# A change to a kernel

A Trainium2 kernel in raw Bass. Each change is traced through the code before it is run; then its result is given, and at the end why.

## The inputs

From the reference program:

~~~python
kernel_name = 'mk_conv_seq_d1_conv_nchw128_f72050'
_drawn_inputs = setup_inputs
def setup_inputs(seed: int = 0):
    np.random.seed(seed)
    _w = jnp.asarray
    def _rec_inputs():
        import jax
        import jax.numpy as jnp
        _gk = jax.random.key(seed)
        x = -0.0003957 + 1 * jax.random.normal(jax.random.fold_in(_gk, 1), (32, 128, 56, 56), jnp.float32)
        return x
    x = _rec_inputs()
    def _L0_conv_setup():
        import jax, jax.numpy as jnp
        import numpy as np
        WL_W = 8
        WL_A = 8
        EPS = 1e-05
        def _quant_ste(x, bits):
            n = float(2 ** (bits - 1) - 1)
            s = jnp.max(jnp.abs(x)) + 1e-12
            xq = jnp.round(x / s * n) / n * s
            return x + jax.lax.stop_gradient(xq - x)
        def _qconv(x, w):
            xq = _quant_ste(x, WL_A)
            wq = _quant_ste(w, WL_W)
            return jax.lax.conv_general_dilated(xq, wq, window_strides=(1, 1), padding=((1, 1), (1, 1)), dimension_numbers=('NCHW', 'OIHW', 'NCHW'))
        def _bn(x, gamma, beta):
            mean = jnp.mean(x, axis=(0, 2, 3), keepdims=True)
            var = jnp.var(x, axis=(0, 2, 3), keepdims=True)
            xn = (x - mean) * jax.lax.rsqrt(var + EPS)
            return xn * gamma[None, :, None, None] + beta[None, :, None, None]
        key = jax.random.key(seed)
        ks = jax.random.split(key, 3)
        B, C, H, W = (32, 128, 56, 56)
        return {'x': jax.random.normal(ks[0], (B, C, H, W), dtype=jnp.float32), 'w1': jax.random.normal(ks[1], (C, C, 3, 3), dtype=jnp.float32) * 0.05, 'gamma1': jnp.ones((C,), dtype=jnp.float32), 'beta1': jnp.zeros((C,), dtype=jnp.float32), 'w2': jax.random.normal(ks[2], (C, C, 3, 3), dtype=jnp.float32) * 0.05, 'gamma2': jnp.ones((C,), dtype=jnp.float32), 'beta2': jnp.zeros((C,), dtype=jnp.float32)}
    _L0_conv_all = _L0_conv_setup()
    _L0_conv_in = {k: v for k, v in _L0_conv_all.items() if k in ('w1', 'gamma1', 'beta1', 'w2', 'gamma2', 'beta2', )}
    del _L0_conv_all
    return {
        "x": x,
        "L0_conv_w1": _L0_conv_in["w1"],
        "L0_conv_gamma1": _L0_conv_in["gamma1"],
        "L0_conv_beta1": _L0_conv_in["beta1"],
        "L0_conv_w2": _L0_conv_in["w2"],
        "L0_conv_gamma2": _L0_conv_in["gamma2"],
        "L0_conv_beta2": _L0_conv_in["beta2"],
    }
def setup_inputs(seed=0):
    import zlib
    import numpy as np
    out = dict(_drawn_inputs(seed))
    spreads = {'L0_conv_gamma1': (1.0, 0.2),
     'L0_conv_beta1': (0.0, 0.1),
     'L0_conv_gamma2': (1.0, 0.2),
     'L0_conv_beta2': (0.0, 0.1)}
    factors = {}
    for name, (base, spread) in spreads.items():
        noise = np.random.default_rng([zlib.crc32(name.encode()), seed]).standard_normal(out[name].shape)
        drawn = base * np.exp(spread * noise) if base else spread * noise
        out[name] = jnp.asarray(drawn.astype(out[name].dtype))
    for name, factor in factors.items():
        out[name] = (out[name] * factor).astype(out[name].dtype)
    return out
~~~

## The kernel

This version passes the check below.

~~~python
from contextlib import ExitStack
import numpy as np
import concourse.bass as bass
from concourse import mybir
ALU = mybir.AluOpType
ACT = mybir.ActivationFunctionType
AX = mybir.AxisListType
F32 = mybir.dt.float32
BF16 = mybir.dt.bfloat16
RMAX = bass.bass_isa.ReduceOp.max
P = 128
LEVELS = 127.0
MAGIC = 12582912.0
TINY = 1e-12
EPS = 1e-5
G = 8
XS = 4
ROWS = 8
def conv_bn_block(nc, x, w1, gamma1, beta1, w2, gamma2, beta2, out):
    B, C, H, W = x.shape
    assert C == P and w1.shape == (P, P, 3, 3) and B % 8 == 0 and H % ROWS == 0
    HW = H * W
    CH = H // ROWS
    CN = ROWS * W
    NG = B // G
    TAPS = 9
    HP, WP = H + 2, W + 2
    BD, AD = 6, 2
    KEPT = NG - 1
    GA, GB, GC, GD = 0, KEPT, 2 * KEPT, 3 * KEPT
    x_d = x.rearrange("b c h w -> c b (h w)")
    w1_d, w2_d = (w.rearrange("o c h w -> o (c h w)") for w in (w1, w2))
    out_d = out.rearrange("b c h w -> c b (h w)")
    y1_d = nc.dram_tensor("y1_spill", (P, B, HW), F32, kind="Internal").ap()
    y2_d = nc.dram_tensor("y2_spill", (P, B, HW), F32, kind="Internal").ap()
    with ExitStack() as ctx:
        def sb(name, shape, dt):
            return ctx.enter_context(nc.sbuf_tensor(name, shape, dt))
        def sem(name):
            return ctx.enter_context(nc.semaphore(name))
        ring = sb("ring", [P, G, HW], F32)
        x_ring = sb("x_ring", [P, XS, HW], F32)
        quant = sb("quant", [P, 2, HP, WP], BF16)
        w_raw = sb("w_raw", [P, 2, P * TAPS], F32)
        w_q = sb("w_q", [P, 2, P * TAPS], BF16)
        w_t = sb("w_t", [P, 2, TAPS, P], BF16)
        ident = sb("ident", [P, P], BF16)
        stats = sb("stats", [P, G, CH, BD], F32)
        found = sb("found", [P, G, AD + 1], F32)
        moments = sb("moments", [P, B, AD + 1], F32)
        spread = sb("spread", [P, BD], F32)
        total = sb("total", [P, AD], F32)
        x_found = sb("x_found", [P, G], F32)
        x_max = sb("x_max", [P, B], F32)
        par = sb("par", [P, 4], F32)
        magic = sb("magic", [P, 1], F32)
        w_part = sb("w_part", [P, 2], F32)
        x_part = sb("x_part", [P, 1], F32)
        z_part = sb("z_part", [P, 1], F32)
        w_range = sb("w_range", [P, 2], F32)
        x_range = sb("x_range", [P, 1], F32)
        z_range = sb("z_range", [P, 1], F32)
        w_steps = sb("w_steps", [P, 2], F32)
        x_steps = sb("x_steps", [P, 1], F32)
        sink = sb("sink", [P, 1], F32)
        names = ("ge_zero", "sign1", "gamma1_abs", "within", "var", "unit", "var_eps", "root", "r", "rr", "scale1",
                 "shift1", "scale2", "shift2", "offset", "top", "z_steps", "z_scale", "z_bias")
        numbers = sb("numbers", [P, len(names)], F32)
        def v(name):
            k = names.index(name)
            return numbers[:, k:k + 1]
        bank = [ctx.enter_context(nc.psum_tensor(f"bank{c}", [P, 512], F32)) for c in range(CH)]
        loaded = [sem(f"loaded{j}") for j in range(G)]
        x_loaded = [sem(f"x_loaded{j}") for j in range(XS)]
        stored = [sem(f"stored{j}") for j in range(G)]
        w_loaded = sem("w_loaded")
        par_loaded = sem("par_loaded")
        ident_zero = sem("ident_zero")
        ident_ready = sem("ident_ready")
        const_ready = sem("const_ready")
        range_found = sem("range_found")
        part_max = sem("part_max")
        all_max = sem("all_max")
        w_rate = sem("w_rate")
        w_scaled = sem("w_scaled")
        w_rounded = sem("w_rounded")
        w_copied = sem("w_copied")
        rate_ready = sem("rate_ready")
        scaled = sem("scaled")
        q_ready = sem("q_ready")
        chunk_ready = sem("chunk_ready")
        evicted = sem("evicted")
        sum_done = sem("sum_done")
        relu_done = sem("relu_done")
        step = sem("step")
        var_ready = sem("var_ready")
        root = sem("root")
        aggregated = sem("aggregated")
        item_counted = sem("item_counted")
        kept = sem("kept")
        max_found = sem("max_found")
        block = ctx.enter_context(nc.Block())
        def first_image(group):
            return (group % NG) * G
        def load_target(group):
            return (group + 1) * 16
        @block.sync
        def _(sp):
            def load(src, group, j):
                sp.dma_start(ring[:, j:j + 1, :],
                             src[:, bass.ds(first_image(group) + j, 1), :]).then_inc(loaded[j], 16)
            for j in range(G):
                load(x_d, 0, j)
            with sp.Fori(1, NG) as i:
                for j in range(G):
                    sp.wait_ge(range_found, (i - 1) * G + j + 1)
                    load(x_d, i, j)
            def spill_and_load(n, first_group, dst, src):
                with sp.Fori(0, KEPT) as i:
                    for j in range(G):
                        item = n * B + i * G + j
                        sp.wait_ge(evicted, CH + (item + 1) * CH)
                        sp.dma_start(dst[:, bass.ds(first_image(first_group + i) + j, 1), :],
                                     ring[:, j:j + 1, :]).then_inc(stored[j], 16)
                        sp.wait_ge(item_counted, item + 1)
                        if n == 0:
                            sp.wait_ge(max_found, item + 1)
                        sp.wait_ge(stored[j], (n * KEPT + i + 1) * 16)
                        load(src, first_group + i + 1, j)
            spill_and_load(0, GB, y1_d, x_d)
            spill_and_load(1, GC, y2_d, y1_d)
            def identity(i, j, k):
                sp.dma_start(x_ring[:, k:k + 1, :],
                             x_d[:, bass.ds(first_image(GD + i) + j, 1), :]).then_inc(x_loaded[k], 16)
            def next_identity(i, j):
                sp.wait_ge(sum_done, i * G + j + 1)
                if j < G - XS:
                    identity(i, j + XS, j)
                else:
                    identity(i + 1, j + XS - G, j - (G - XS))
            for j in range(XS):
                identity(0, j, j)
            with sp.Fori(0, NG - 1) as i:
                for j in range(G):
                    next_identity(i, j)
                    sp.wait_ge(stored[j], (2 * KEPT + i + 1) * 16)
                    load(y2_d, GD + i + 1, j)
            for j in range(G - XS):
                next_identity(NG - 1, j)
            for j in range(G):
                sp.wait_ge(stored[j], (2 * KEPT + NG) * 16)
        @block.gpsimd
        def _(pool):
            nc.gpsimd.memset(ident[:], 0.0).then_inc(ident_zero, 1)
            pool.wait_ge(ident_zero, 1)
            nc.gpsimd.affine_select(out=ident[:], in_=ident[:], compare_op=ALU.not_equal, fill=1.0, base=0,
                                    pattern=[[-1, P]], channel_multiplier=1).then_inc(ident_ready, 1)
            pool.wait_ge(part_max, 1)
            nc.gpsimd.partition_all_reduce(w_range[:], w_part[:], P, RMAX).then_inc(all_max, 1)
            pool.wait_ge(part_max, 2)
            nc.gpsimd.partition_all_reduce(x_range[:], x_part[:], P, RMAX).then_inc(all_max, 1)
            pool.wait_ge(part_max, 3)
            nc.gpsimd.partition_all_reduce(z_range[:], z_part[:], P, RMAX).then_inc(all_max, 1)
        @block.tensor
        def _(pe):
            pe.wait_ge(ident_ready, 1)
            for n in range(2):
                pe.wait_ge(w_rounded, n + 1)
                taps = w_q[:, n, :].rearrange("p (c t) -> p t c", t=TAPS)
                for t in range(TAPS):
                    turned = bank[2 * n + t // 8][:].bitcast(BF16)
                    mm = pe.transpose(turned[:, (t % 8) * P:(t % 8 + 1) * P], taps[:, t, :], ident[:])
                mm.then_inc(chunk_ready, 1)
            def convolve(n):
                with pe.Fori(0, B // 2) as i:
                    for j in range(2):
                        item = n * B + i * 2 + j
                        pe.wait_ge(q_ready, item + 1)
                        for c in range(CH):
                            pe.wait_ge(evicted, item * CH + c + 1)
                            for t in range(TAPS):
                                ky, kx = t // 3, t % 3
                                mm = pe.matmul(bank[c][:, 0:CN], w_t[:, n, t, :],
                                               quant[:, j, c * ROWS + ky:c * ROWS + ky + ROWS, kx:kx + W],
                                               start=(t == 0), stop=(t == TAPS - 1))
                            mm.then_inc(chunk_ready, 1)
            pe.wait_ge(w_copied, 2)
            convolve(0)
            convolve(1)
        @block.scalar
        def _(act):
            act.dma_start(w_raw[:, 0, :], w1_d).then_inc(w_loaded, 16)
            act.dma_start(w_raw[:, 1, :], w2_d).then_inc(w_loaded, 16)
            for k, vec in enumerate((gamma1, beta1, gamma2, beta2)):
                act.dma_start(par[:, k:k + 1], vec.rearrange("(p o) -> p o", o=1)).then_inc(par_loaded, 16)
            act.wait_ge(w_rate, 1)
            for n in range(2):
                nc.scalar.activation(w_raw[:, n, :], w_raw[:, n, :], ACT.Identity, bias=magic[:],
                                     scale=w_steps[:, n:n + 1]).then_inc(w_scaled, 1)
            for n in range(2):
                act.wait_ge(chunk_ready, n + 1)
                nc.scalar.copy(w_t[:, n, 0:8, :], bank[2 * n][:].bitcast(BF16).rearrange("p (t o) -> p t o", o=P))
                last = nc.scalar.copy(w_t[:, n, 8, :], bank[2 * n + 1][:].bitcast(BF16)[:, 0:P])
                last.then_inc(w_copied, 1)
            act.wait_ge(w_copied, 2)
            nc.scalar.copy(sink[:], magic[:]).then_inc(evicted, CH)
            def scale_item(n, group, j):
                here = ring[:, j, :]
                act.wait_ge(loaded[j], load_target(group))
                if n == 0:
                    op = nc.scalar.activation(here, here, ACT.Identity, bias=magic[:], scale=x_steps[:])
                else:
                    op = nc.scalar.activation(here, here, ACT.Relu, bias=v("z_bias"), scale=v("z_scale"))
                op.then_inc(scaled, 1)
            def turn(n, first_group, i, last):
                for j in range(G):
                    if j + 1 < G:
                        scale_item(n, first_group + i, j + 1)
                    elif not last:
                        scale_item(n, first_group + i + 1, 0)
                    item = n * B + i * G + j
                    for c in range(CH):
                        act.wait_ge(chunk_ready, 2 + item * CH + c + 1)
                        nc.scalar.copy(ring[:, j, c * CN:(c + 1) * CN], bank[c][:, 0:CN]).then_inc(evicted, 1)
            for n, first_group in ((0, GB), (1, GC)):
                act.wait_ge(rate_ready, n + 1)
                scale_item(n, first_group, 0)
                with act.Fori(0, NG - 1) as i:
                    turn(n, first_group, i, False)
                turn(n, first_group, NG - 1, True)
                act.wait_ge(var_ready, n + 1)
                nc.scalar.activation(v("root"), v("var_eps"), ACT.Sqrt).then_inc(root, 1)
            act.wait_ge(rate_ready, 3)
            with act.Fori(0, NG) as i:
                for j in range(G):
                    here = ring[:, j:j + 1, :]
                    act.wait_ge(sum_done, i * G + j + 1)
                    nc.scalar.activation(here, here, ACT.Relu, bias=v("shift2")).then_inc(relu_done, 1)
                    act.wait_ge(relu_done, i * G + j + 1)
                    act.dma_start(out_d[:, bass.ds(first_image(GD + i) + j, 1), :], here).then_inc(stored[j], 16)
        @block.vector
        def _(dve):
            links = [0]
            def link(op):
                links[0] += 1
                op.then_inc(step, 1)
                dve.wait_ge(step, links[0])
            nc.vector.memset(magic[:], MAGIC)
            link(nc.vector.memset(quant[:], 0.0))
            dve.wait_ge(w_loaded, 32)
            nc.vector.tensor_reduce(w_part[:], w_raw[:], AX.X, ALU.max,
                                    apply_absolute_value=True).then_inc(part_max, 1)
            dve.wait_ge(par_loaded, 64)
            link(nc.vector.tensor_scalar(v("ge_zero"), par[:, 0:1], 0.0, None, ALU.is_ge))
            link(nc.vector.tensor_scalar(v("sign1"), v("ge_zero"), 2.0, -1.0, ALU.mult, ALU.add))
            link(nc.vector.tensor_tensor(v("gamma1_abs"), par[:, 0:1], v("sign1"), ALU.mult))
            dve.wait_ge(all_max, 1)
            link(nc.vector.tensor_scalar(w_range[:], w_range[:], TINY, None, ALU.add))
            link(nc.vector.reciprocal(w_steps[:], w_range[:]))
            nc.vector.tensor_scalar(w_steps[:], w_steps[:], LEVELS, None, ALU.mult).then_inc(w_rate, 1)
            def x_ranges(lo, hi):
                with dve.Fori(lo, hi) as i:
                    for j in range(G):
                        dve.wait_ge(loaded[j], load_target(i))
                        nc.vector.tensor_reduce(x_found[:, j:j + 1], ring[:, j, :], AX.X, ALU.max,
                                                apply_absolute_value=True).then_inc(range_found, 1)
                    dve.wait_ge(range_found, (i + 1) * G)
                    nc.vector.tensor_copy(x_max[:, bass.ds(i * G, G)], x_found[:]).then_inc(kept, 1)
                    dve.wait_ge(kept, i + 1)
            x_ranges(0, 1)
            dve.wait_ge(w_scaled, 1)
            nc.vector.tensor_scalar(w_q[:, 0, :], w_raw[:, 0, :], MAGIC, v("sign1"),
                                    ALU.subtract, ALU.mult).then_inc(w_rounded, 1)
            dve.wait_ge(w_scaled, 2)
            nc.vector.tensor_scalar(w_q[:, 1, :], w_raw[:, 1, :], MAGIC, None,
                                    ALU.subtract).then_inc(w_rounded, 1)
            x_ranges(1, NG)
            dve.wait_ge(kept, NG)
            nc.vector.tensor_reduce(x_part[:], x_max[:], AX.X, ALU.max).then_inc(part_max, 1)
            dve.wait_ge(all_max, 2)
            link(nc.vector.tensor_scalar(x_range[:], x_range[:], TINY, None, ALU.add))
            link(nc.vector.reciprocal(x_steps[:], x_range[:]))
            nc.vector.tensor_scalar(x_steps[:], x_steps[:], LEVELS, None, ALU.mult).then_inc(rate_ready, 1)
            def round_item(n, item, j, reuse=True):
                dve.wait_ge(scaled, item + 1)
                if reuse:
                    dve.wait_ge(chunk_ready, 2 + (item - 1) * CH)
                here = ring[:, j, :].rearrange("p (h w) -> p h w", w=W)
                inside = quant[:, j % 2, 1:H + 1, 1:W + 1]
                if n == 0:
                    op = nc.vector.tensor_scalar(inside, here, MAGIC, None, ALU.subtract)
                else:
                    op = nc.vector.tensor_scalar(inside, here, MAGIC, MAGIC, ALU.add, ALU.subtract)
                op.then_inc(q_ready, 1)
            def aggregate(j):
                nc.vector.bn_aggr(found[:, j, 0:AD],
                                  stats[:, j, :, :].rearrange("p c s -> p (c s)")).then_inc(aggregated, 1)
            def keep(n, i, lo, hi):
                nc.vector.tensor_copy(moments[:, bass.ds(i * G + lo, hi - lo), :],
                                      found[:, lo:hi, :]).then_inc(kept, 1)
            def turn(n, i, last):
                for j in range(G):
                    item = n * B + i * G + j
                    if j > 0:
                        dve.wait_ge(item_counted, item)
                    if j + 1 < G or not last:
                        round_item(n, item + 1, (j + 1) % G)
                    if j > 0:
                        aggregate(j - 1)
                    for c in range(CH):
                        dve.wait_ge(evicted, CH + item * CH + c + 1)
                        op = nc.vector.bn_stats(stats[:, j, c, :], ring[:, j, c * CN:(c + 1) * CN])
                    op.then_inc(item_counted, 1)
                    if n == 0:
                        nc.vector.tensor_reduce(found[:, j, AD:AD + 1], ring[:, j, :], AX.X,
                                                ALU.max).then_inc(max_found, 1)
                dve.wait_ge(item_counted, n * B + (i + 1) * G)
                if n == 0:
                    dve.wait_ge(max_found, (i + 1) * G)
                dve.wait_ge(aggregated, n * B + (i + 1) * G - 1)
                keep(n, i, 0, G - 1)
                aggregate(G - 1)
                dve.wait_ge(aggregated, n * B + (i + 1) * G)
                keep(n, i, G - 1, G)
                dve.wait_ge(kept, NG + 2 * (n * NG + i + 1))
            def batch_norm(n, gamma, beta, x_rng):
                dve.wait_ge(kept, NG + (n + 1) * 2 * NG)
                link(nc.vector.bn_stats(spread[:], moments[:, :, 0]))
                link(nc.vector.bn_aggr(total[:], spread[:]))
                link(nc.vector.tensor_reduce(v("within"), moments[:, :, 1], AX.X, ALU.add))
                link(nc.vector.scalar_tensor_tensor(v("var"), v("within"), 1.0 / B, total[:, 1:2], ALU.mult, ALU.add))
                link(nc.vector.tensor_scalar(v("unit"), x_rng, 1.0 / LEVELS, None, ALU.mult))
                link(nc.vector.tensor_scalar(v("unit"), v("unit"), w_range[:, n:n + 1], 1.0 / LEVELS,
                                             ALU.mult, ALU.mult))
                link(nc.vector.tensor_scalar(v("var_eps"), v("var"), v("unit"), v("unit"), ALU.mult, ALU.mult))
                op = nc.vector.tensor_scalar(v("var_eps"), v("var_eps"), EPS, None, ALU.add)
                op.then_inc(var_ready, 1)
                dve.wait_ge(root, n + 1)
                link(nc.vector.reciprocal(v("r"), v("root")))
                link(nc.vector.tensor_scalar(v("rr"), v("r"), v("r"), v("var_eps"), ALU.mult, ALU.mult))
                link(nc.vector.tensor_scalar(v("rr"), v("rr"), -0.5, 1.5, ALU.mult, ALU.add))
                link(nc.vector.tensor_scalar(v("r"), v("r"), v("rr"), v("unit"), ALU.mult, ALU.mult))
                link(nc.vector.tensor_tensor(v(f"scale{n + 1}"), v("r"), gamma, ALU.mult))
                link(nc.vector.tensor_tensor(v("offset"), total[:, 0:1], v(f"scale{n + 1}"), ALU.mult))
                link(nc.vector.tensor_tensor(v(f"shift{n + 1}"), beta, v("offset"), ALU.subtract))
            for n in range(2):
                dve.wait_ge(rate_ready, n + 1)
                round_item(n, n * B, 0, reuse=(n == 1))
                with dve.Fori(0, NG - 1) as i:
                    turn(n, i, False)
                turn(n, NG - 1, True)
                if n == 0:
                    batch_norm(0, v("gamma1_abs"), par[:, 1:2], x_range[:])
                    link(nc.vector.tensor_reduce(v("top"), moments[:, :, AD], AX.X, ALU.max))
                    link(nc.vector.tensor_scalar(v("top"), v("top"), v("scale1"), v("shift1"), ALU.mult, ALU.add))
                    nc.vector.tensor_scalar(z_part[:], v("top"), 0.0, None, ALU.max).then_inc(part_max, 1)
                    dve.wait_ge(all_max, 3)
                    link(nc.vector.tensor_scalar(z_range[:], z_range[:], TINY, None, ALU.add))
                    link(nc.vector.reciprocal(v("z_steps"), z_range[:]))
                    link(nc.vector.tensor_scalar(v("z_steps"), v("z_steps"), LEVELS, None, ALU.mult))
                    link(nc.vector.tensor_tensor(v("z_scale"), v("scale1"), v("z_steps"), ALU.mult))
                    nc.vector.tensor_tensor(v("z_bias"), v("shift1"), v("z_steps"), ALU.mult).then_inc(rate_ready, 1)
            batch_norm(1, par[:, 2:3], par[:, 3:4], z_range[:])
            nc.vector.tensor_copy(sink[:], v("shift2")).then_inc(rate_ready, 1)
            with dve.Fori(0, NG) as i:
                for j in range(G):
                    here = ring[:, j, :]
                    dve.wait_ge(loaded[j], load_target(GD + i))
                    dve.wait_ge(x_loaded[j % XS], (i * (G // XS) + j // XS + 1) * 16)
                    nc.vector.scalar_tensor_tensor(here, here, v("scale2"), x_ring[:, j % XS, :],
                                                   ALU.mult, ALU.add).then_inc(sum_done, 1)
def kernel(**inputs):
    import concourse.bacc as bacc
    from concourse.bass_utils import run_bass_kernel_spmd
    names = ["x", "L0_conv_w1", "L0_conv_gamma1", "L0_conv_beta1", "L0_conv_w2", "L0_conv_gamma2", "L0_conv_beta2"]
    nc = bacc.Bacc("TRN2", target_bir_lowering=False, num_devices=1)
    arrays, args = {}, []
    for name in names:
        a = np.ascontiguousarray(inputs[name])
        arrays[f"in_{name}"] = a
        args.append(nc.dram_tensor(f"in_{name}", a.shape, mybir.dt.from_np(a.dtype), kind="ExternalInput").ap())
    shape = arrays["in_x"].shape
    args.append(nc.dram_tensor("out_0", shape, F32, kind="ExternalOutput").ap())
    conv_bn_block(nc, *args)
    result = run_bass_kernel_spmd(nc, [arrays], core_ids=[0])
    return result.results[0]["out_0"]
~~~

## The check

Each version is built for the chip and then run in the instruction-level simulator with its race detector on. The run must end, and the outputs must be finite and agree with the reference within bounds. A version can fail by a data race, a semaphore race, a deadlock, NaN or inf, wrong values, a read of memory that it has not written, or a refusal by the build. The simulator fills memory that was never written with NaN and refuses most reads of bytes that still belong to an earlier tile.

## Change 1, to the kernel above

~~~diff
--- before.py
+++ after.py
@@ -7,6 +7,7 @@
 AX = mybir.AxisListType
 F32 = mybir.dt.float32
 BF16 = mybir.dt.bfloat16
+U8 = mybir.dt.uint8
 RMAX = bass.bass_isa.ReduceOp.max
 P = 128
 LEVELS = 127.0
@@ -27,12 +28,17 @@
     HP, WP = H + 2, W + 2
     BD, AD = 6, 2
     KEPT = NG - 1
-    GA, GB, GC, GD = 0, KEPT, 2 * KEPT, 3 * KEPT
+    GA, GB, GC = 0, KEPT, 2 * KEPT
+    KEEPERS = tuple(range(0, G, G // (G // NG)))
+    AGAIN = tuple(j for j in range(G) if j not in KEEPERS)
+    NK, NA = len(KEEPERS), len(AGAIN)
+    assert NK * NG == G and NA * NG == KEPT * G and NA % 2 == 0
+    PARTS = ((0, (CH + 1) // 2), ((CH + 1) // 2, CH))
     x_d = x.rearrange("b c h w -> c b (h w)")
     w1_d, w2_d = (w.rearrange("o c h w -> o (c h w)") for w in (w1, w2))
     out_d = out.rearrange("b c h w -> c b (h w)")
     y1_d = nc.dram_tensor("y1_spill", (P, B, HW), F32, kind="Internal").ap()
-    y2_d = nc.dram_tensor("y2_spill", (P, B, HW), F32, kind="Internal").ap()
+    z8_d = nc.dram_tensor("z8_spill", (P, KEPT * G, HW), U8, kind="Internal").ap()
     with ExitStack() as ctx:
         def sb(name, shape, dt):
             return ctx.enter_context(nc.sbuf_tensor(name, shape, dt))
@@ -41,6 +47,7 @@
         ring = sb("ring", [P, G, HW], F32)
         x_ring = sb("x_ring", [P, XS, HW], F32)
         quant = sb("quant", [P, 2, HP, WP], BF16)
+        z8 = sb("z8", [P, 2, HW], U8)
         w_raw = sb("w_raw", [P, 2, P * TAPS], F32)
         w_q = sb("w_q", [P, 2, P * TAPS], BF16)
         w_t = sb("w_t", [P, 2, TAPS, P], BF16)
@@ -73,6 +80,8 @@
         loaded = [sem(f"loaded{j}") for j in range(G)]
         x_loaded = [sem(f"x_loaded{j}") for j in range(XS)]
         stored = [sem(f"stored{j}") for j in range(G)]
+        z8_stored = [sem(f"z8_stored{k}") for k in range(2)]
+        z8_loaded = [sem(f"z8_loaded{k}") for k in range(2)]
         w_loaded = sem("w_loaded")
         par_loaded = sem("par_loaded")
         ident_zero = sem("ident_zero")
@@ -90,6 +99,7 @@
         q_ready = sem("q_ready")
         chunk_ready = sem("chunk_ready")
         evicted = sem("evicted")
+        z8_ready = sem("z8_ready")
         sum_done = sem("sum_done")
         relu_done = sem("relu_done")
         step = sem("step")
@@ -100,6 +110,10 @@
         kept = sem("kept")
         max_found = sem("max_found")
         block = ctx.enter_context(nc.Block())
+        def inside(k):
+            return quant[:, k, 1:H + 1, 1:W + 1]
+        def bytes_of(k):
+            return z8[:, k, :].rearrange("p (h w) -> p h w", w=W)
         def first_image(group):
             return (group % NG) * G
         def load_target(group):
@@ -115,40 +129,38 @@
                 for j in range(G):
                     sp.wait_ge(range_found, (i - 1) * G + j + 1)
                     load(x_d, i, j)
-            def spill_and_load(n, first_group, dst, src):
-                with sp.Fori(0, KEPT) as i:
-                    for j in range(G):
-                        item = n * B + i * G + j
-                        sp.wait_ge(evicted, CH + (item + 1) * CH)
-                        sp.dma_start(dst[:, bass.ds(first_image(first_group + i) + j, 1), :],
-                                     ring[:, j:j + 1, :]).then_inc(stored[j], 16)
-                        sp.wait_ge(item_counted, item + 1)
-                        if n == 0:
-                            sp.wait_ge(max_found, item + 1)
-                        sp.wait_ge(stored[j], (n * KEPT + i + 1) * 16)
-                        load(src, first_group + i + 1, j)
-            spill_and_load(0, GB, y1_d, x_d)
-            spill_and_load(1, GC, y2_d, y1_d)
-            def identity(i, j, k):
-                sp.dma_start(x_ring[:, k:k + 1, :],
-                             x_d[:, bass.ds(first_image(GD + i) + j, 1), :]).then_inc(x_loaded[k], 16)
-            def next_identity(i, j):
-                sp.wait_ge(sum_done, i * G + j + 1)
-                if j < G - XS:
-                    identity(i, j + XS, j)
-                else:
-                    identity(i + 1, j + XS - G, j - (G - XS))
+            with sp.Fori(0, KEPT) as i:
+                for j in range(G):
+                    item = i * G + j
+                    sp.wait_ge(evicted, CH + (item + 1) * CH)
+                    sp.dma_start(y1_d[:, bass.ds(first_image(GB + i) + j, 1), :],
+                                 ring[:, j:j + 1, :]).then_inc(stored[j], 16)
+                    sp.wait_ge(item_counted, item + 1)
+                    sp.wait_ge(max_found, item + 1)
+                    sp.wait_ge(stored[j], (i + 1) * 16)
+                    load(x_d, GB + i + 1, j)
+            def identity(i, j):
+                image = (first_image(GC + KEPT) + i * NK + KEEPERS.index(j) if j in KEEPERS
+                         else (first_image(GC) + i * NA + AGAIN.index(j)) % B)
+                sp.dma_start(x_ring[:, j % XS:j % XS + 1, :],
+                             x_d[:, bass.ds(image, 1), :]).then_inc(x_loaded[j % XS], 16)
             for j in range(XS):
-                identity(0, j, j)
+                identity(0, j)
+            with sp.Fori(0, KEPT) as i:
+                for j in range(G):
+                    item = i * G + j
+                    sp.wait_ge(q_ready, B + item + 1)
+                    load(y1_d, GC + i + 1, j)
+            def turn(i, last):
+                for j in range(G):
+                    if j + XS < G or not last:
+                        sp.wait_ge(stored[j], (KEPT + (i + 1) * len(PARTS)) * 16)
+                        identity(i + (j + XS) // G, (j + XS) % G)
             with sp.Fori(0, NG - 1) as i:
-                for j in range(G):
-                    next_identity(i, j)
-                    sp.wait_ge(stored[j], (2 * KEPT + i + 1) * 16)
-                    load(y2_d, GD + i + 1, j)
-            for j in range(G - XS):
-                next_identity(NG - 1, j)
+                turn(i, False)
+            turn(NG - 1, True)
             for j in range(G):
-                sp.wait_ge(stored[j], (2 * KEPT + NG) * 16)
+                sp.wait_ge(stored[j], (KEPT + NG * len(PARTS)) * 16)
         @block.gpsimd
         def _(pool):
             nc.gpsimd.memset(ident[:], 0.0).then_inc(ident_zero, 1)
@@ -171,10 +183,10 @@
                     turned = bank[2 * n + t // 8][:].bitcast(BF16)
                     mm = pe.transpose(turned[:, (t % 8) * P:(t % 8 + 1) * P], taps[:, t, :], ident[:])
                 mm.then_inc(chunk_ready, 1)
-            def convolve(n):
-                with pe.Fori(0, B // 2) as i:
+            def convolve(n, first, items):
+                with pe.Fori(0, items // 2) as i:
                     for j in range(2):
-                        item = n * B + i * 2 + j
+                        item = first + i * 2 + j
                         pe.wait_ge(q_ready, item + 1)
                         for c in range(CH):
                             pe.wait_ge(evicted, item * CH + c + 1)
@@ -185,8 +197,9 @@
                                                start=(t == 0), stop=(t == TAPS - 1))
                             mm.then_inc(chunk_ready, 1)
             pe.wait_ge(w_copied, 2)
-            convolve(0)
-            convolve(1)
+            convolve(0, 0, B)
+            convolve(1, B, B)
+            convolve(1, 2 * B, NA * NG)
         @block.scalar
         def _(act):
             act.dma_start(w_raw[:, 0, :], w1_d).then_inc(w_loaded, 16)
@@ -204,6 +217,16 @@
                 last.then_inc(w_copied, 1)
             act.wait_ge(w_copied, 2)
             nc.scalar.copy(sink[:], magic[:]).then_inc(evicted, CH)
+            def z8_load(i, k):
+                act.dma_start(z8[:, k % 2:k % 2 + 1, :],
+                              z8_d[:, bass.ds(i * NA + k, 1), :]).then_inc(z8_loaded[k % 2], 16)
+            def restore(i, k, last=False):
+                act.wait_ge(z8_loaded[k % 2], (i * (NA // 2) + k // 2 + 1) * 16)
+                act.wait_ge(chunk_ready, 2 + (2 * B + i * NA + k - 1) * CH)
+                nc.scalar.copy(inside(k % 2), bytes_of(k % 2)).then_inc(q_ready, 1)
+                if k + 2 < NA or not last:
+                    act.wait_ge(q_ready, 2 * B + i * NA + k + 1)
+                    z8_load(i + (k + 2) // NA, (k + 2) % NA)
             def scale_item(n, group, j):
                 here = ring[:, j, :]
                 act.wait_ge(loaded[j], load_target(group))
@@ -218,26 +241,60 @@
                         scale_item(n, first_group + i, j + 1)
                     elif not last:
                         scale_item(n, first_group + i + 1, 0)
-                    item = n * B + i * G + j
-                    for c in range(CH):
-                        act.wait_ge(chunk_ready, 2 + item * CH + c + 1)
-                        nc.scalar.copy(ring[:, j, c * CN:(c + 1) * CN], bank[c][:, 0:CN]).then_inc(evicted, 1)
+                    if n == 0:
+                        item = i * G + j
+                        for c in range(CH):
+                            act.wait_ge(chunk_ready, 2 + item * CH + c + 1)
+                            nc.scalar.copy(ring[:, j, c * CN:(c + 1) * CN], bank[c][:, 0:CN]).then_inc(evicted, 1)
+                    elif not last:
+                        item = i * G + j
+                        act.wait_ge(q_ready, B + item + 1)
+                        if j >= 2:
+                            act.wait_ge(z8_stored[j % 2], (i * (G // 2) + j // 2) * 16)
+                        nc.scalar.copy(bytes_of(j % 2), inside(j % 2)).then_inc(z8_ready, 1)
+                        act.wait_ge(z8_ready, item + 1)
+                        act.dma_start(z8_d[:, bass.ds(item, 1), :],
+                                      z8[:, j % 2:j % 2 + 1, :]).then_inc(z8_stored[j % 2], 16)
+                if n == 1 and not last:
+                    for k in range(2):
+                        act.wait_ge(z8_stored[k], (i + 1) * (G // 2) * 16)
             for n, first_group in ((0, GB), (1, GC)):
                 act.wait_ge(rate_ready, n + 1)
                 scale_item(n, first_group, 0)
                 with act.Fori(0, NG - 1) as i:
                     turn(n, first_group, i, False)
                 turn(n, first_group, NG - 1, True)
+                if n == 1:
+                    z8_load(0, 0)
+                    z8_load(0, 1)
+                    restore(0, 0)
                 act.wait_ge(var_ready, n + 1)
                 nc.scalar.activation(v("root"), v("var_eps"), ACT.Sqrt).then_inc(root, 1)
+            def finish(i, j):
+                for part, (lo, hi) in enumerate(PARTS):
+                    if j in KEEPERS:
+                        act.wait_ge(sum_done, (i * NK + KEEPERS.index(j)) * len(PARTS) + part + 1)
+                    else:
+                        act.wait_ge(evicted, CH + (2 * B + i * NA + AGAIN.index(j)) * CH + hi)
+                    here = x_ring[:, j % XS:j % XS + 1, lo * CN:hi * CN]
+                    nc.scalar.activation(here, here, ACT.Relu, bias=v("shift2")).then_inc(relu_done, 1)
+                    act.wait_ge(relu_done, (i * G + j) * len(PARTS) + part + 1)
+                    act.dma_start(out_image(i, j, lo, hi), here).then_inc(stored[j], 16)
+            def out_image(i, j, lo, hi):
+                image = (first_image(GC + KEPT) + i * NK + KEEPERS.index(j) if j in KEEPERS
+                         else (first_image(GC) + i * NA + AGAIN.index(j)) % B)
+                return out_d[:, bass.ds(image, 1), lo * CN:hi * CN]
+            def last_turn(i, last):
+                for j in range(G):
+                    if j in AGAIN:
+                        k = AGAIN.index(j) + 1
+                        if k < NA or not last:
+                            restore(i + k // NA, k % NA, last)
+                    finish(i, j)
             act.wait_ge(rate_ready, 3)
-            with act.Fori(0, NG) as i:
-                for j in range(G):
-                    here = ring[:, j:j + 1, :]
-                    act.wait_ge(sum_done, i * G + j + 1)
-                    nc.scalar.activation(here, here, ACT.Relu, bias=v("shift2")).then_inc(relu_done, 1)
-                    act.wait_ge(relu_done, i * G + j + 1)
-                    act.dma_start(out_d[:, bass.ds(first_image(GD + i) + j, 1), :], here).then_inc(stored[j], 16)
+            with act.Fori(0, NG - 1) as i:
+                last_turn(i, False)
+            last_turn(NG - 1, True)
         @block.vector
         def _(dve):
             links = [0]
@@ -286,11 +343,10 @@
                 if reuse:
                     dve.wait_ge(chunk_ready, 2 + (item - 1) * CH)
                 here = ring[:, j, :].rearrange("p (h w) -> p h w", w=W)
-                inside = quant[:, j % 2, 1:H + 1, 1:W + 1]
                 if n == 0:
-                    op = nc.vector.tensor_scalar(inside, here, MAGIC, None, ALU.subtract)
+                    op = nc.vector.tensor_scalar(inside(j % 2), here, MAGIC, None, ALU.subtract)
                 else:
-                    op = nc.vector.tensor_scalar(inside, here, MAGIC, MAGIC, ALU.add, ALU.subtract)
+                    op = nc.vector.tensor_scalar(inside(j % 2), here, MAGIC, MAGIC, ALU.add, ALU.subtract)
                 op.then_inc(q_ready, 1)
             def aggregate(j):
                 nc.vector.bn_aggr(found[:, j, 0:AD],
@@ -299,22 +355,39 @@
                 nc.vector.tensor_copy(moments[:, bass.ds(i * G + lo, hi - lo), :],
                                       found[:, lo:hi, :]).then_inc(kept, 1)
             def turn(n, i, last):
+                def counted(items):
+                    if n == 0:
+                        dve.wait_ge(item_counted, items)
+                    else:
+                        dve.wait_ge(evicted, CH + items * CH)
                 for j in range(G):
                     item = n * B + i * G + j
                     if j > 0:
-                        dve.wait_ge(item_counted, item)
+                        counted(item)
                     if j + 1 < G or not last:
+                        if n == 1 and j > 0 and not last:
+                            dve.wait_ge(z8_ready, i * G + j)
                         round_item(n, item + 1, (j + 1) % G)
                     if j > 0:
                         aggregate(j - 1)
                     for c in range(CH):
-                        dve.wait_ge(evicted, CH + item * CH + c + 1)
-                        op = nc.vector.bn_stats(stats[:, j, c, :], ring[:, j, c * CN:(c + 1) * CN])
-                    op.then_inc(item_counted, 1)
+                        in_slot = ring[:, j, c * CN:(c + 1) * CN]
+                        if n == 0:
+                            dve.wait_ge(evicted, CH + item * CH + c + 1)
+                            op = nc.vector.bn_stats(stats[:, j, c, :], in_slot)
+                        else:
+                            dve.wait_ge(chunk_ready, 2 + item * CH + c + 1)
+                            op = nc.vector.bn_stats(stats[:, j, c, :], bank[c][:, 0:CN])
+                            if last:
+                                op = nc.vector.tensor_copy(in_slot, bank[c][:, 0:CN])
+                            op.then_inc(evicted, 1)
                     if n == 0:
+                        op.then_inc(item_counted, 1)
                         nc.vector.tensor_reduce(found[:, j, AD:AD + 1], ring[:, j, :], AX.X,
                                                 ALU.max).then_inc(max_found, 1)
-                dve.wait_ge(item_counted, n * B + (i + 1) * G)
+                if n == 1 and not last:
+                    dve.wait_ge(z8_ready, (i + 1) * G)
+                counted(n * B + (i + 1) * G)
                 if n == 0:
                     dve.wait_ge(max_found, (i + 1) * G)
                 dve.wait_ge(aggregated, n * B + (i + 1) * G - 1)
@@ -362,13 +435,27 @@
                     nc.vector.tensor_tensor(v("z_bias"), v("shift1"), v("z_steps"), ALU.mult).then_inc(rate_ready, 1)
             batch_norm(1, par[:, 2:3], par[:, 3:4], z_range[:])
             nc.vector.tensor_copy(sink[:], v("shift2")).then_inc(rate_ready, 1)
+            def add_identity(i, j):
+                x_slot = x_ring[:, j % XS, :]
+                dve.wait_ge(x_loaded[j % XS], (i * (G // XS) + j // XS + 1) * 16)
+                if j in KEEPERS:
+                    k = KEEPERS.index(j)
+                    for lo, hi in PARTS:
+                        here = x_slot[:, lo * CN:hi * CN]
+                        nc.vector.scalar_tensor_tensor(here, ring[:, i * NK + k, lo * CN:hi * CN], v("scale2"), here,
+                                                       ALU.mult, ALU.add).then_inc(sum_done, 1)
+                else:
+                    item = 2 * B + i * NA + AGAIN.index(j)
+                    for c in range(CH):
+                        here = x_slot[:, c * CN:(c + 1) * CN]
+                        dve.wait_ge(chunk_ready, 2 + item * CH + c + 1)
+                        nc.vector.scalar_tensor_tensor(here, bank[c][:, 0:CN], v("scale2"), here,
+                                                       ALU.mult, ALU.add).then_inc(evicted, 1)
+            def last_turn(i):
+                for j in range(G):
+                    add_identity(i, j)
             with dve.Fori(0, NG) as i:
-                for j in range(G):
-                    here = ring[:, j, :]
-                    dve.wait_ge(loaded[j], load_target(GD + i))
-                    dve.wait_ge(x_loaded[j % XS], (i * (G // XS) + j // XS + 1) * 16)
-                    nc.vector.scalar_tensor_tensor(here, here, v("scale2"), x_ring[:, j % XS, :],
-                                                   ALU.mult, ALU.add).then_inc(sum_done, 1)
+                last_turn(i)
 def kernel(**inputs):
     import concourse.bacc as bacc
     from concourse.bass_utils import run_bass_kernel_spmd
~~~

### Trace

1. The diff in order.
   - `U8`: new dtype.
   - Constants: `KEEPERS`, `AGAIN` and `PARTS` replace `GD`.
   - Memory: `z8_d` replaces `y2_d`; SBUF gains `z8`.
   - Semaphores: `z8_stored`, `z8_loaded` and `z8_ready` are new.
   - sync: one y1 spill loop, y1 reloads gated on `q_ready`, and identity loads gated on `stored`.
   - tensor: a third `convolve(1, 2 * B, NA * NG)`.
   - scalar: `restore`, packing of `quant` into `z8`, and `finish`.
   - vector: second-pass statistics straight from PSUM, eviction counts, and `add_identity`.

2. Constants. B=32, G=8, NG=4, KEPT=3, CH=7. `range(0, 8, 4)` gives KEEPERS (0,4) and AGAIN (1,2,3,5,6,7), so NK=2 and NA=6. The asserts hold: 2*4=8, 6*4=24. PARTS is (0,4),(4,7). GB=3, GC=6.

3. Space. `z8` adds 2*3136 = 6272 bytes per partition. The large buffers are 100352 + 50176 + 13456 + 6272 + 9216 + 4608 + 4608, about 188.7 thousand bytes, and the small ones add under 4 thousand. About 208 KiB (212992 bytes) is usable, so it fits.

4. Image order. Pass two handles groups 6,7,8,9: images 16.., 24.., 0.., 8... The first three groups are packed at `z8_d` index `i*G+j`, 0 to 23. The replay image is `(16 + i*6 + a) % 32`, running 16..31 then 0..7, which matches. Kept images are 8..15, with `ring` slot `i*NK+k` and image `8+i*2+k`. Both sides agree.

5. y1 spill and reload. The spill writes groups 3,4,5 (images 24, 0, 8); the reload reads groups 7,8,9, the same images. Each spill is waited on by `stored[j]` at 16, 32, 48. Are `ring` slots free at reload? Statistics now read `bank[c]`, so the slot's last reader is `round_item`, and `sp.wait_ge(q_ready, B + item + 1)` follows it. In the last turn DVE copies banks into slot j only after chunks of that item exist, hence after its rounding. No hazard found there.

6. `z8` packing. ACT copies `inside(j % 2)` after `q_ready` B+item+1. Could rounding overwrite `quant` before that copy? Rounding j+1 hits the slot of j-1; the wait `z8_ready, i * G + j` covers item j-1. Turn ends wait for `(i + 1) * G`. Reuse of `z8` for j≥2 waits `(i*4 + j//2)*16`; j=0,1 of the next trip are covered by the turn-end `z8_stored` waits. Values are integers 0..127 and exact in both uint8 and bf16.

7. Progress in pass two. ACT scales j+1 before packing j, and DVE's rounding of j+1 needs the packing of j-1, which precedes it on ACT. At j=7 ACT waits for `loaded[0]` of the next group, released by the rounding of item 0. No cycle.

8. `evicted` changes producer: ACT in pass one, DVE afterwards. Item 32 can start only after rounding that follows `rate_ready` 2, which follows all of pass one's evictions. Ordered. In the final group `bn_stats` has no increment of its own and the following `tensor_copy` does; DVE is strict FIFO and the wait is on the later operation, with `aggregate` another operation behind.

9. `q_ready` also changes producer: DVE for items 0..63, ACT `restore` for 64..87. Is DVE's last increment (item 63, taking the count to 64) ordered before ACT's first? `restore(0, 0)` waits `z8_loaded[0]` ≥ 16 and `chunk_ready` ≥ 2 + (64-1)*7 = 443, which says that items 0..62 are convolved. Item 63 is not among them.

10. What does finishing item 62 imply about rounding 63? DVE in j=6 of the last turn runs `counted(62)`, then `round_item(1, 63, 7)`, then the chunks of item 62. PE for item 62 needs `q_ready` ≥ 63 and, for its last chunk, `evicted` ≥ 62*7+7 = 441: item 61's last chunk. DVE makes that increment before it issues the rounding of 63. So PE can raise `chunk_ready` to 443 while that rounding is still running.

11. Is there another path from that rounding to ACT? ACT's last turn does only `scale_item`; its final one needs `loaded[7]` for group 9, whose reload waited `q_ready` ≥ 56. `z8_load(0, 0)` has no further wait, and the `z8_stored` waits concern items up to 55. ACT's `var_ready` wait stands after `restore(0, 0)`. No path carries the rounding of 63.

12. Consequence. PE's next wait after item 62 is `pe.wait_ge(q_ready, 64)`. From 63, either DVE's rounding of item 63 or ACT's restore of item 64 can meet it. In the bad order PE passes that wait before item 63 is there. PE's item 62 is 63 matmuls of 448 columns, probably longer than one rounding, so values may well come out right; durations are not an ordering. This is a semaphore race by the code's dependencies.

13. Later `q_ready` increments: `restore` waits for its own total 65 before loading again, and `restore(0, 1)` waits `chunk_ready` for item 63, which needs the count. The fault lies only at the boundary.

14. `quant` memory at the boundary: `restore(0, 0)` writes slot 0, last read by item 62, closed by 443. Later restores of item k wait for k-1 items in total count, thus for the slot's reader k-2.

15. Tail. `x_loaded` targets `(i*2 + j//4 + 1)*16` match one load per slot use. `stored[j]` reaches (3 + 2(i+1))*16 only when both parts land, before `identity` refills the slot. `scalar_tensor_tensor` has a single PSUM tensor input, as the Trainium skill's PSUM rules require for VectorE. `finish` waits `evicted` 7 + (64+i*6+a)*7 + hi, after the chunk sums, and `relu_done` counts two per image. The dynamic index `ring[:, i * NK + k, ...]` is a plain integer expression rather than `bass.ds`; its legality cannot be settled from the printed lines.

16. Forecast. The memory accesses traced are closed by waits. The fault met first is `q_ready` at the handover: DVE's 64th increment and ACT's 65th are unordered, and PE's wait for 64 can be met by either. The race detector is expected to report it even when the usual timing would yield right values; the remaining doubt is whether it judges by dependency or by the observed run.

Verdict before the run: it fails with a semaphore race (chance of passing: 23 in 100).

### Result

The version failed with a semaphore race.

~~~text
SemaphoreRace: Activation (I-1773) increments semaphore 138:q_ready from 64 to 65 and is not ordered after PE (I-3860)'s wait for it >= 64, which can be met by DVE (I-3455) (incremented it to 64) and also by this update: on hardware the wait may pass after either.
~~~

## Trying a fix

Steps 9 to 12 found it: PE's wait for `q_ready` at 64 belongs to item 63, DVE's 64th increment is its rounding, and Activation's 64 to 65 is `restore(0, 0)`. Activation must wait for the 64th increment before making its own; only this handover lacks that order.

~~~diff
--- before.py
+++ after.py
@@ -268,4 +268,5 @@
                     z8_load(0, 0)
                     z8_load(0, 1)
+                    act.wait_ge(q_ready, 2 * B)
                     restore(0, 0)
                 act.wait_ge(var_ready, n + 1)
~~~

With `act.wait_ge(q_ready, 2 * B)`, Activation's increment to 65 follows all 64 that PE's wait counts, so that wait cannot be met by 65 in place of DVE's 64th. Every later increment is Activation's own. The wait closes no cycle: item 63's rounding needs only scaling already issued and item 61's convolution. No space or count changes. A second fault that this race hid, in the replay or the final stores, is the remaining risk. Chance of passing: 85 in 100.

The patched version passed the check.

The pass confirms that the added wait closes the reported race and that no cycle or hidden second fault stops the check; the patched version was not run on a chip. It cures the fault: PE's wait for item 63 now needs DVE's rounding. What it gives up is the freedom of the copy in `restore(0, 0)` to overlap that rounding. The "must" in the text before the run is too strict: waiting instead for `chunk_ready` at 444, the first chunk of item 63, would put Activation's increment after PE's wait, which is also safe.

## Why change 1 failed

For a wait for at least a count, an increment that it did not count is safe when ordered after the wait, or after the increments that the wait counted. Before the change, DVE alone incremented `q_ready`, in its own order.

The message says that the wait may pass after either. If ACT's increment passes it, that wait does not show that item 63 is fully written; the Trainium skill says that engines synchronize only through semaphores.

The trace in hindsight. The forecast was right, and steps 9 to 11 decided it.

Step 12's comfort measures the wrong window: "PE's item 62 is 63 matmuls of 448 columns, probably longer than one rounding". Only the last chunk's 9 matmuls wait for 441; the other 54 may finish before the rounding starts. What also delays ACT's increment is ACT's copy. The estimate was a guess, not run.

The result settles step 16's doubt: the detector judges by order. The patched version, with the same `ring[:, i * NK + k, ...]`, settles step 15's doubt about the index. No second fault was named.

To carry over. When a change makes a second engine continue a counting semaphore, check at the handover that the new engine's first increment is ordered after the old producer's last increment, or after the last wait meant for the old producer. A wait on the consumer's progress that stops one item short does neither by itself.
